# A change to a kernel

A Trainium2 kernel in raw Bass. Each change is traced through the code before it is run; then its result is given, and at the end why.

## The inputs

From the reference program:

~~~python
kernel_name = 'mk_pixart_resid_d1_seqx_r4_71a25c'
~~~

The reference program's inputs, by name, type and shape:

~~~text
x: float32 [4, 512, 512]
ctx_2048: float32 [4, 512, 512]
itok_B_779_1933: int32 [4]
L0_ffn_gate_w: float32 [8, 512]
L0_ffn_w1: float32 [8, 512, 352]
L0_ffn_w2: float32 [8, 352, 512]
L0_ffn_w3: float32 [8, 512, 352]
L0_ffn_sw1: float32 [512, 352]
L0_ffn_sw2: float32 [352, 512]
L0_ffn_sw3: float32 [512, 352]
~~~

## The kernel

This version passes the check below. Parts that the changes do not touch are left out, as marked.

~~~python
from contextlib import ExitStack
import numpy as np
import concourse.bass as bass
from concourse import mybir
ALU = mybir.AluOpType
ACT = mybir.ActivationFunctionType
AX = mybir.AxisListType
F32 = mybir.dt.float32
F32R = mybir.dt.float32r
BF16 = mybir.dt.bfloat16
I32 = mybir.dt.int32
U32 = mybir.dt.uint32
P = 128
EPS = 1e-5
HEADS = 8
DH = 64
SCALE = 1.0 / (DH ** 0.5 * float(np.log(20)))
def spread_blocks(sp, blocks, rows, landed):
    for a in range(4):
        sp.dma_start(blocks[a * 32:(a + 1) * 32], rows[:, bass.ts(a, P)]).then_inc(landed, 16)
def turn_blocks(nc, turned, blocks):
    return nc.vector.transpose(turned.rearrange("p c (i q) -> p q c i", q=4),
                               blocks.rearrange("p q (i c) -> p q c i", c=turned.shape[1]))
def part_sum(part):
    return 32 if part == 2 else 16
def load_part(sp, weights, part, w, landed):
    f = weights["f"][part]
    if part < 2:
        sp.dma_start(f[:, :, :], w.rearrange("(p c) h -> p c h", p=P)).then_inc(landed, 16)
        return
    m = f.shape[1] - 1
    H = w.shape[0]
    sp.dma_start(f[:, 0:m, :], w[0:m * P].rearrange("(m p) n -> p m n", p=P)).then_inc(landed, 16)
    sp.dma_start(f[0:H - m * P, m, :], w[m * P:H]).then_inc(landed, 16)
def split_high(nc, weights, part, p, made):
    f, hi = weights["f"][part], weights["hi"][p][part]
    if part < 2:
        nc.scalar.activation(hi[:, :, :], f[:, :, :], ACT.Copy).then_inc(made, 1)
        return
    m, r = f.shape[1] - 1, weights["last_rows"]
    nc.scalar.activation(hi[:, 0:m, :], f[:, 0:m, :], ACT.Copy).then_inc(made, 1)
    nc.scalar.activation(hi[0:r, m, :], f[0:r, m, :], ACT.Copy).then_inc(made, 1)
def split_low(nc, weights, part, p, made):
    f, hi, lo = weights["f"][part], weights["hi"][p][part], weights["lo"][p][part]
    if part < 2:
        nc.vector.tensor_tensor(lo[:, :, :], f[:, :, :], hi[:, :, :].bitcast(F32), ALU.subtract).then_inc(made, 1)
        return
    m, r = f.shape[1] - 1, weights["last_rows"]
    nc.vector.tensor_tensor(lo[:, 0:m, :], f[:, 0:m, :], hi[:, 0:m, :].bitcast(F32), ALU.subtract).then_inc(made, 1)
    nc.vector.tensor_tensor(lo[0:r, m, :], f[0:r, m, :], hi[0:r, m, :].bitcast(F32), ALU.subtract).then_inc(made, 1)
def attention_block(nc, ctx, dims, dram, keep):
    B, C, L = dims["B"], dims["C"], dims["L"]
    NH = B * HEADS
    NT = B * C // P
    KC = L // P
    def sb(name, shape, dt=F32):
        return ctx.enter_context(nc.sbuf_tensor(name, shape, dt))
    def sem(name):
        return ctx.enter_context(nc.semaphore(name))
    x1, xt = keep["x1"], keep["xt"]
    ident, ones_f = keep["ident"], keep["ones_f"]
    gate_t, logits_t, weights = keep["gate_t"], keep["logits_t"], keep["weights"]
    E, H = dims["E"], dims["H"]
    xd = [sb(f"xd{p}", [P, L]) for p in range(2)]
    kd = [sb(f"kd{p}", [P, L]) for p in range(2)]
    k_rows = [sb(f"k_rows{p}", [P, 4, P]) for p in range(2)]
    q_f = sb("q_f", [DH, L])
    q_hi = [sb(f"q_hi{p}", [P, L], F32R) for p in range(2)]
    q_lo = [sb(f"q_lo{p}", [P, L], F32R) for p in range(2)]
    k_hl = [sb(f"k_hl{p}", [P, L], F32R) for p in range(2)]
    k_h1 = [sb(f"k_h1{p}", [P, L], F32R) for p in range(2)]
    v_t = [sb(f"v_t{p}", [P, KC, 3, DH]) for p in range(2)]
    probs = [sb(f"probs{p}", [P, KC, L]) for p in range(2)]
    diag = sb("diag", [P, KC, P], F32R)
    numer = sb("numer", [P, L])
    sums_t = sb("sums_t", [P, L])
    recip_col = sb("recip_col", [P, L // 32])
    recip = sb("recip", [P, L])
    attn = sb("attn", [P, L])
    x_hat = [sb(f"x_hat{p}", [P, L]) for p in range(2)]
    x_blocks = [sb(f"x_blocks{p}", [P, 4, P]) for p in range(2)]
    x_turned = sb("x_turned", [P, KC, P])
    gate_sb = sb("gate_sb", [E, L])
    neg_ident = sb("neg_ident", [P, P])
    ones_r = sb("ones_r", [P, P], F32R)
    zeros_f = sb("zeros_f", [P, L])
    stats = [sb(f"stats{p}", [P, 6]) for p in range(2)]
    mv = [sb(f"mv{p}", [P, 2]) for p in range(2)]
    rstd = [sb(f"rstd{p}", [P, 2]) for p in range(2)]
    var_e = sb("var_e", [P, 1])
    minus_half = sb("minus_half", [P, 1])
    stats2 = sb("stats2", [P, 6])
    mv2 = sb("mv2", [P, 2])
    rstd2 = sb("rstd2", [P, 2])
    qmax = [sb(f"qmax{p}", [P, KC]) for p in range(2)]
    len_i = sb("len_i", [P, B], I32)
    len_f = sb("len_f", [P, B])
    len_ln = sb("len_ln", [P, B])
    s_pair = sb("s_pair", [P, NH // 2])
    ps_max = ctx.enter_context(nc.psum_tensor("ps_max", [P, 2, L], F32))
    ps_s = ctx.enter_context(nc.psum_tensor("ps_s", [P, KC, L], F32))
    ps_o = [ctx.enter_context(nc.psum_tensor(f"ps_o{p}", [P, L], F32)) for p in range(2)]
    len_landed = sem("len_landed")
    x1_landed = sem("x1_landed")
    x_landed = [sem(f"x_landed{p}") for p in range(2)]
    k_landed = [sem(f"k_landed{p}") for p in range(2)]
# ... lines 107 to 118 left out
    qhi_made = sem("qhi_made")
    khi_made = sem("khi_made")
    kh1_made = sem("kh1_made")
    qf_made = sem("qf_made")
    qlo_made = sem("qlo_made")
    klo_made = sem("klo_made")
    max_ready = sem("max_ready")
    max_taken = sem("max_taken")
    diag_made = sem("diag_made")
    row_ready = sem("row_ready")
    row_made = sem("row_made")
    v_made = sem("v_made")
    s_ready = sem("s_ready")
    exp_done = sem("exp_done")
    pv_done = sem("pv_done")
    numer_made = sem("numer_made")
    sums_turned = sem("sums_turned")
    recip_made = sem("recip_made")
    attn_made = sem("attn_made")
    x1_made = sem("x1_made")
    stats2_raw = sem("stats2_raw")
    stats2_made = sem("stats2_made")
    rstd2_made = sem("rstd2_made")
    xhat_made = sem("xhat_made")
    xhat_stored = sem("xhat_stored")
    blocks_landed = sem("blocks_landed")
    blocks_turned = sem("blocks_turned")
    xt_made = sem("xt_made")
    gate_landed = sem("gate_landed")
    gate_turned = sem("gate_turned")
    gate_made = sem("gate_made")
    logits_ready = sem("logits_ready")
    logits_made = sem("logits_made")
    w_landed = [sem(f"shared_w{n}_landed") for n in (1, 3, 2)]
    whi_made = sem("shared_whi_made")
    wlo_made = sem("shared_wlo_made")
    pool_passed, act_passed, dve_passed, sp_passed = (sem(f"{e}_passed") for e in ("pool", "act", "dve", "sp"))
    x_rows = dram["x"].rearrange("b (h d) l -> (b h) d l", d=DH)
    c_rows = dram["ctx"].rearrange("b (h d) l -> (b h) d l", d=DH)
    xn_rows = dram["xn"]
    k_pairs = dram["ctx"].rearrange("b (i g j) (a f) -> (b i) a j g f", g=4, j=32, a=4)
    head_rows = [slice(0, DH), slice(DH, P)]
    def within(i, p, ahead=0):
        return not isinstance(i, int) or 0 <= 2 * i + p + ahead < NH
    block = ctx.enter_context(nc.Block("attention"))
    @block.sync
    def _(sp):
        def load(i, b):
            for p in range(2):
                if not isinstance(i, int) or i >= 1:
                    heads = 2 * i + (p - 1)
                    if not isinstance(i, int):
                        heads = sp.snap(heads)
                    sp.wait_ge(klo_made, heads)
                    sp.wait_ge(qlo_made, heads)
                    sp.wait_ge(kh1_made, heads)
                    sp.sem_inc(sp_passed, 1)
                for half in head_rows:
                    sp.dma_start(xd[p][half, :], x_rows[2 * i + p]).then_inc(x_landed[p], 16)
                for half in head_rows:
                    sp.dma_start(kd[p][half, :], c_rows[2 * i + p]).then_inc(k_landed[p], 16)
            if not isinstance(i, int) or i >= 2:
                pairs = i - 1 if isinstance(i, int) else sp.snap(i - 1)
                sp.wait_ge(v_made, pairs)
                sp.sem_inc(sp_passed, 1)
            for a in range(4):
                sp.dma_start(k_rows[b][a * 32:(a + 1) * 32, :, :], k_pairs[i, a]).then_inc(rows_landed[b], 16)
        def store(t, b):
            made, turned = t + 1, t - 1
            if not isinstance(t, int):
                made, turned = sp.snap(made), sp.snap(turned)
            sp.wait_ge(xhat_made, made)
            if not isinstance(t, int):
                sp.sem_inc(sp_passed, 1)
            if not isinstance(t, int) or t >= 2:
                sp.wait_ge(blocks_turned, turned)
            if not isinstance(t, int):
                sp.sem_inc(sp_passed, 1)
            spread_blocks(sp, x_blocks[b], x_hat[b], blocks_landed)
            sp.dma_start(xn_rows[bass.ts(t, P), :], x_hat[b][:, :]).then_inc(xhat_stored, 16)
        def load_x1(tiles):
            rows = dram["x"].rearrange("b (t p) l -> p (b t) l", p=P)
            sp.dma_start(x1[:, tiles, :], rows[:, tiles]).then_inc(x1_landed, 16)
        load(0, 0)
        sp.dma_start(len_i[:, :], dram["lengths"].partition_broadcast(P)).then_inc(len_landed, 16)
        sp.dma_start(gate_sb[:, :], dram["gate"]).then_inc(gate_landed, 16)
        load_x1(slice(0, NT // 2))
        load(1, 1)
        sp.wait_ge(consts_made, 1)
        sp.dma_start(xn_rows[NT * P:NT * P + P, :], zeros_f[:, :]).then_inc(pad_stored, 16)
        sp.dma_start(dram["out"][NT * P:NT * P + P, :], zeros_f[:, :]).then_inc(pad_stored, 16)
        load(2, 0)
        load_x1(slice(NT // 2, NT))
        load(3, 1)
        for i in range(4, 6):
            load(i, i % 2)
            store(i - 4, i % 2)
        with sp.Fori(1, (NT - 4) // 2) as k:
            for b in range(2):
                load(k * 2 + (4 + b), b)
                store(k * 2 + b, b)
        for n, w in enumerate((dram["sw1"], dram["sw3"], dram["sw2"])):
            load_part(sp, weights, n, w, w_landed[n])
        for t in range(NT - 4, NT):
            store(t, t % 2)
        sp.wait_ge(xhat_stored, 16 * NT)
        sp.wait_ge(pad_stored, 32)
    @block.gpsimd
    def _(pool):
        nc.gpsimd.memset(ident[:, :], 0.0).then_inc(ident_zero, 1)
        pool.wait_ge(ident_zero, 1)
        nc.gpsimd.affine_select(out=ident[:, :], in_=ident[:, :], compare_op=ALU.not_equal, fill=1.0, base=0,
                                pattern=[[-1, P]], channel_multiplier=1).then_inc(ident_made, 1)
        nc.gpsimd.memset(minus_half[:, :], -0.5).then_inc(ident_zero, 1)
        pool.wait_ge(ident_zero, 2)
        def inverse_sigma(made, count, mean_var, out):
            nc.gpsimd.tensor_scalar(var_e[:, :], mean_var[:, 1:2], EPS, None, ALU.add).then_inc(rstd_step, 1)
            pool.wait_ge(rstd_step, count * 2 + 1)
            nc.gpsimd.tensor_tensor(out[:, 0:1], var_e[:, :], minus_half[:, :], ALU.pow).then_inc(rstd_step, 1)
            pool.wait_ge(rstd_step, count * 2 + 2)
            pool.sem_inc(pool_passed, 1)
            nc.gpsimd.tensor_scalar(out[:, 1:2], mean_var[:, 0:1], out[:, 0:1], -1.0, ALU.mult,
                                    ALU.mult).then_inc(made, 1)
        def queries(i, p, calls):
            pool.wait_ge(stats_made, 2 * i + p + 1)
            pool.sem_inc(pool_passed, 1)
            inverse_sigma(rstd_made, calls, mv[p], rstd[p])
            pool.wait_ge(rstd_made, 2 * i + p + 1)
            pool.wait_ge(khi_made, 2 * i + p + 1)
            nc.gpsimd.tensor_tensor(k_hl[p][DH:P, :], kd[p][DH:P, :], k_hl[p][DH:P, :].bitcast(F32),
                                    ALU.subtract).then_inc(klo_made, 1)
# ... lines 250 to 260 left out
        def add_attention(i):
            pool.wait_ge(attn_made, i + 1)
            nc.gpsimd.tensor_tensor(x1[:, i, :], x1[:, i, :], attn[:, :], ALU.add).then_inc(x1_made, 1)
            pool.wait_ge(x1_made, i + 1)
            pool.sem_inc(pool_passed, 1)
        def tile_sigma(t, calls):
            if not isinstance(t, int) or t >= 1:
                pool.wait_ge(xhat_made, t)
            pool.wait_ge(stats2_made, t + 1)
            pool.sem_inc(pool_passed, 1)
            inverse_sigma(rstd2_made, calls, mv2, rstd2)
        for n in range(3):
            queries(n // 2, n % 2, n)
        def pair(i, calls):
            later = within(i, 0, 3)
            if later:
                queries(i + 1, 1, calls)
            if isinstance(i, int) and i == 1:
                pool.wait_ge(x1_landed, 32)
            if not isinstance(i, int) or i >= 1:
                add_attention(i - 1)
            if within(i, 0, 4):
                queries(i + 2, 0, calls + 1)
            if not isinstance(i, int) or i >= 1:
                tile_sigma(i - 1, calls + 2 if within(i, 0, 4) else calls + 1 if later else calls)
        pair(0, 3)
        pair(1, 5)
# ... lines 288 to 295 left out
    def _(act):
        def highs(i, p):
            act.wait_ge(k_landed[p], 32 * (i + 1))
            if not isinstance(i, int) or i >= 1:
                act.wait_ge(s_ready, 2 * (2 * i + p - 1))
            nc.scalar.activation(k_hl[p][:, :], kd[p][:, :], ACT.Copy).then_inc(khi_made, 1)
            act.wait_ge(rstd_made, 2 * i + p + 1)
            act.wait_ge(x_landed[p], 32 * (i + 1))
            nc.scalar.activation(q_hi[p][:, :], xd[p][:, :], ACT.Identity, scale=rstd[p][:, 0:1],
                                 bias=rstd[p][:, 1:2]).then_inc(qhi_made, 1)
            nc.scalar.activation(k_h1[p][0:DH, :], kd[p][0:DH, :], ACT.Copy).then_inc(kh1_made, 1)
        def max_row(i, p):
            act.wait_ge(row_ready, 2 * i + p + 1)
            nc.scalar.activation(q_lo[p][DH:DH + 1, :], ps_max[DH:DH + 1, 0, :], ACT.Copy).then_inc(row_made, 1)
        def exponents(i, p):
            if not isinstance(i, int) or i >= 1:
                act.wait_ge(pv_done, 2 * i + p - 1)
            for half in range(2):
                c = slice(half * KC // 2, (half + 1) * KC // 2)
                act.wait_ge(s_ready, 2 * (2 * i + p) + half + 1)
                act.sem_inc(act_passed, 1)
                nc.scalar.activation(probs[p][:, c, :], ps_s[:, c, :], ACT.Exp,
                                     scale=s_pair[:, bass.ts(i, 1)]).then_inc(exp_done, 1)
        def numerators(i, p):
            act.wait_ge(pv_done, 2 * i + p + 1)
            if not isinstance(i, int) or i >= 1:
                act.wait_ge(attn_made, i)
            rows = head_rows[p]
            nc.scalar.activation(numer[rows, :], ps_o[p][rows, :], ACT.Copy).then_inc(numer_made, 1)
        def tile_norm(t, b):
            act.wait_ge(rstd2_made, t + 1)
            if not isinstance(t, int) or t >= 1:
                act.wait_ge(xhat_stored, 16 * t)
                act.wait_ge(blocks_landed, 64 * t)
            nc.scalar.activation(x_hat[b][:, :], x1[:, bass.ts(t, 1), :].rearrange("p o l -> p (o l)"), ACT.Identity,
                                 scale=rstd2[:, 0:1], bias=rstd2[:, 1:2]).then_inc(xhat_made, 1)
        def tile_copy(t):
            act.wait_ge(blocks_turned, t + 1)
            nc.scalar.activation(xt[:, :, bass.ts(t, P)], x_turned[:, :, :], ACT.Copy).then_inc(xt_made, 1)
        def step(i, p, b):
            if within(i, p, -1):
                numerators(*((i - 1, 1) if p == 0 else (i, 0)))
            if within(i, p, 1):
                exponents(*((i, 1) if p == 0 else (i + 1, 0)))
            if within(i, p, 3):
                highs(*((i + 1, 1) if p == 0 else (i + 2, 0)))
            if within(i, p, 2):
                max_row(i + 1, p)
            if p == 0 and within(i, p, -4):
                tile_norm(i - 2, b)
            if p and within(i, p, -7):
                tile_copy(i - 3)
        def weights_high(part):
            act.wait_ge(w_landed[part], part_sum(part))
            split_high(nc, weights, part, 0, whi_made)
        act.wait_ge(consts_made, 1)
        highs(0, 0)
        act.wait_ge(len_cast, 1)
        nc.scalar.activation(len_ln[:, :], len_f[:, :], ACT.Ln).then_inc(len_logged, 1)
        highs(0, 1)
        act.wait_ge(gate_turned, 1)
        nc.scalar.activation(gate_t[:, :, :], ps_o[1][:, 0:KC * E].rearrange("p (c e) -> p c e", c=KC),
                             ACT.Copy).then_inc(gate_made, 1)
        max_row(0, 0)
        act.wait_ge(scale_made, 1)
        exponents(0, 0)
        highs(1, 0)
        max_row(0, 1)
        for i in range(4):
            step(i, 0, i % 2)
            step(i, 1, i % 2)
        with act.Fori(0, (NT - 6) // 2) as k:
            for b in range(2):
                step(k * 2 + (4 + b), 0, b)
                step(k * 2 + (4 + b), 1, b)
        step(NT - 2, 0, 0)
        step(NT - 2, 1, 0)
        weights_high(0)
        step(NT - 1, 0, 1)
        weights_high(1)
        step(NT - 1, 1, 1)
        weights_high(2)
        numerators(NT - 1, 1)
        tile_norm(NT - 2, 0)
        tile_copy(NT - 3)
        def logits(q):
            act.wait_ge(logits_ready, q + 1)
            nc.scalar.activation(logits_t[:, bass.ts(q, L)], ps_max[0:E, q % 2, :], ACT.Copy).then_inc(logits_made, 1)
        logits(0)
        tile_copy(NT - 2)
        tile_norm(NT - 1, 1)
        for q in range(1, dims["early_logits"]):
            logits(q)
        tile_copy(NT - 1)
    @block.vector
    def _(dve):
        nc.vector.memset(zeros_f[:, :], 0.0).then_inc(consts_made, 1)
        nc.vector.memset(ones_f[:, :], 1.0)
        for b in range(2):
            last = nc.vector.memset(v_t[b][:, :, 1, :], 1.0)
        last.then_inc(consts_made, 1)
        dve.wait_ge(consts_made, 2)
        nc.vector.tensor_copy(ones_r[:, :], ones_f[:, :])
        for p in range(2):
            nc.vector.tensor_copy(q_lo[p][DH:96, :], zeros_f[DH:96, :])
            nc.vector.tensor_copy(k_h1[p][DH:96, :], zeros_f[DH:96, :]).then_inc(consts_made, 1)
        dve.wait_ge(consts_made, 4)
        for p in range(2):
            nc.vector.tensor_scalar(k_h1[p][DH:DH + 1, :], zeros_f[DH:DH + 1, :], 1.0, None,
                                    ALU.add).then_inc(consts_made, 1)
        dve.wait_ge(ident_made, 1)
        nc.vector.tensor_scalar(neg_ident[:, :], ident[:, :], -1.0, None, ALU.mult).then_inc(consts_made, 1)
        def head_stats(i, p):
            dve.wait_ge(x_landed[p], 32 * (i + 1))
            nc.vector.bn_stats(stats[p][:, :], xd[p][:, :]).then_inc(stats_raw, 1)
            if not isinstance(i, int) or i >= 1:
                dve.wait_ge(rstd_made, 2 * i + p - 1)
            dve.wait_ge(stats_raw, 2 * i + p + 1)
            dve.sem_inc(dve_passed, 1)
            nc.vector.bn_aggr(mv[p][:, :], stats[p][:, :]).then_inc(stats_made, 1)
        def values(i, b, turns):
            dve.wait_ge(rows_landed[b], 64 * (turns + 1))
            if not isinstance(i, int) or i >= 2:
                dve.wait_ge(pv_done, 2 * i - 2)
            for p in range(2):
                last = nc.vector.transpose(v_t[b][:, :, 2 * p, :].rearrange("p c (g j) -> p g c j", g=2),
                                           k_rows[b][:, 2 * p:2 * p + 2, :].rearrange("p g (j c) -> p g c j", c=KC))
            last.then_inc(v_made, 1)
        def take_max(i, p, half):
            dve.wait_ge(max_ready, 2 * (2 * i + p) + half + 1)
            nc.vector.tensor_reduce(qmax[p][:, 2 * half:2 * half + 2], ps_max[:, :, :], AX.X,
                                    ALU.max).then_inc(max_taken, 1)
        def spread_max(i, p):
            dve.wait_ge(max_taken, 2 * (2 * i + p) + 2)
            if not isinstance(i, int) or i >= 1 or p:
                dve.wait_ge(row_ready, 2 * i + p)
            nc.vector.tensor_tensor(diag[:, :, :], neg_ident[:, :].unsqueeze(1).to_broadcast([P, KC, P]),
                                    qmax[p][:, :].unsqueeze(2).to_broadcast([P, KC, P]),
                                    ALU.mult).then_inc(diag_made, 1)
        def turn_sums(i, p):
            dve.wait_ge(pv_done, 2 * i + p + 1)
            if not isinstance(i, int) or i >= 1:
                dve.wait_ge(recip_made, 2 * i - 1)
            nc.vector.transpose(sums_t[head_rows[p], :], ps_o[p][head_rows[1 - p], :]).then_inc(sums_turned, 1)
        def normalize(i):
            dve.wait_ge(sums_turned, 2 * i + 2)
            nc.vector.reciprocal(recip_col[:, :],
                                 sums_t[:, :].rearrange("p (b c) -> p b c", c=32)[:, :, 0]).then_inc(recip_made, 1)
            dve.wait_ge(recip_made, 2 * i + 1)
            nc.vector.transpose(recip[:, :],
                                recip_col[:, :].unsqueeze(2).to_broadcast([P, L // 32, 32])).then_inc(recip_made, 1)
            dve.wait_ge(recip_made, 2 * i + 2)
            dve.wait_ge(numer_made, 2 * i + 2)
            if not isinstance(i, int) or i >= 1:
                dve.wait_ge(x1_made, i)
            nc.vector.tensor_tensor(attn[:, :], numer[:, :], recip[:, :], ALU.mult).then_inc(attn_made, 1)
        def tile_stats(t):
            dve.wait_ge(x1_made, t + 1)
            if not isinstance(t, int) or t >= 1:
                dve.wait_ge(rstd2_made, t)
            nc.vector.bn_stats(stats2[:, :], x1[:, t, :]).then_inc(stats2_raw, 1)
            dve.wait_ge(stats2_raw, t + 1)
            dve.sem_inc(dve_passed, 1)
            nc.vector.bn_aggr(mv2[:, :], stats2[:, :]).then_inc(stats2_made, 1)
        def tile_turn(t, b):
            dve.wait_ge(blocks_landed, 64 * (t + 1))
            if not isinstance(t, int) or t >= 1:
                dve.wait_ge(xt_made, t)
            turn_blocks(nc, x_turned[:, :, :], x_blocks[b]).then_inc(blocks_turned, 1)
        head_stats(0, 0)
        head_stats(0, 1)
        dve.wait_ge(len_landed, 16)
        nc.vector.tensor_copy(len_f[:, :], len_i[:, :]).then_inc(len_cast, 1)
        take_max(0, 0, 0)
        take_max(0, 0, 1)
        spread_max(0, 0)
        dve.wait_ge(len_logged, 1)
        nc.vector.tensor_scalar(s_pair[:, :].rearrange("p (b h) -> p b h", b=B),
                                len_ln[:, :].unsqueeze(2).to_broadcast([P, B, HEADS // 2]), SCALE, None,
                                ALU.mult).then_inc(scale_made, 1)
        values(0, 0, 0)
        head_stats(1, 0)
        take_max(0, 1, 0)
        take_max(0, 1, 1)
        spread_max(0, 1)
        def step(i, p, b, turns):
            if within(i, p, -1):
                turn_sums(*((i - 1, 1) if p == 0 else (i, 0)))
            if within(i, p, 2):
                take_max(i + 1, p, 0)
            if within(i, p, 3):
                head_stats(*((i + 1, 1) if p == 0 else (i + 2, 0)))
            if within(i, p, 2):
                take_max(i + 1, p, 1)
                spread_max(i + 1, p)
            if p and within(i, p, 1):
                values(i + 1, 1 - b, turns + b)
            if p and within(i, p, -2):
                tile_stats(i - 1)
            if p and within(i, p, -7):
                tile_turn(i - 3, 1 - b)
            if p == 0 and within(i, p, -1):
                normalize(i - 1)
        for i in range(4):
            step(i, 0, i % 2, i // 2)
            step(i, 1, i % 2, i // 2)
        with dve.Fori(0, (NT - 6) // 2) as k:
            for b in range(2):
                step(k * 2 + (4 + b), 0, b, k + 2)
                step(k * 2 + (4 + b), 1, b, k + 2)
        def weights_low(part):
            dve.wait_ge(whi_made, part + 1)
            split_low(nc, weights, part, 0, wlo_made)
        step(NT - 2, 0, 0, NT // 2 - 1)
        step(NT - 2, 1, 0, NT // 2 - 1)
        step(NT - 1, 0, 1, NT // 2 - 1)
        weights_low(0)
        step(NT - 1, 1, 1, NT // 2 - 1)
        weights_low(1)
        turn_sums(NT - 1, 1)
        tile_turn(NT - 3, 1)
        normalize(NT - 1)
        tile_turn(NT - 2, 0)
        tile_stats(NT - 1)
        dve.wait_ge(whi_made, 4)
        weights_low(2)
        tile_turn(NT - 1, 1)
    @block.tensor
    def _(pe):
        def max_scores(i, p, half):
            pe.wait_ge(klo_made, 2 * i + p + 1)
            pe.wait_ge(qhi_made, 2 * i + p + 1)
            if half or p or not isinstance(i, int) or i >= 1:
                pe.wait_ge(max_taken, 2 * (2 * i + p) + half)
            if half == 0 and (p or not isinstance(i, int) or i >= 1):
                pe.wait_ge(row_made, 2 * i + p)
            for j in range(2):
                last = nc.tensor.matmul(ps_max[:, j, :], q_hi[p][:, bass.ts(2 * half + j, P)], k_hl[p][:, :],
                                        start=True, stop=True)
            last.then_inc(max_ready, 1)
        def spread_row(i, p):
            pe.wait_ge(diag_made, 2 * i + p + 1)
            nc.tensor.matmul(ps_max[:, 0, :], ones_r[:, :], diag[:, :, :], start=True,
                             stop=True).then_inc(row_ready, 1)
        def chunk_keys(k, c, rows):
            return k[0:rows, c:L:KC]
        def scores_high(i, p):
            if p or not isinstance(i, int) or i >= 1:
                pe.wait_ge(exp_done, 2 * (2 * i + p))
            for c in range(KC):
                nc.tensor.matmul(ps_s[:, c, :], chunk_keys(k_hl[p], c, P), q_hi[p][:, :], start=True, stop=False)
        def scores_low(i, p):
            pe.wait_ge(row_made, 2 * i + p + 1)
            pe.wait_ge(kh1_made, 2 * i + p + 1)
            pe.wait_ge(qlo_made, 2 * i + p + 1)
            for c in range(KC):
                last = nc.tensor.matmul(ps_s[:, c, :], chunk_keys(k_h1[p], c, 96), q_lo[p][0:96, :],
                                        start=False, stop=True)
                if c % 2:
                    last.then_inc(s_ready, 1)
        def weigh_values(i, p, b, chunks):
            for c in chunks:
                if c == 0:
                    pe.wait_ge(v_made, i + 1)
                    if not isinstance(i, int) or i >= 1:
                        pe.wait_ge(numer_made, 2 * i + p - 1)
                        pe.wait_ge(sums_turned, 2 * i + p - 1)
# ... lines 563 to 568 left out
            if KC - 1 in chunks:
                last.then_inc(pv_done, 1)
        def step(i, p, b, turns):
            following = (i, 1) if p == 0 else (i + 1, 0)
            if within(i, p, 1):
                scores_high(*following)
            if within(i, p, 2):
                max_scores(i + 1, p, 0)
            if within(i, p, 1):
                scores_low(*following)
            weigh_values(i, p, b, [0])
            if within(i, p, 2):
                max_scores(i + 1, p, 1)
            weigh_values(i, p, b, [1, 2, 3])
            if within(i, p, 2):
                spread_row(i + 1, p)
        pe.wait_ge(ident_made, 1)
# ... lines 586 to 609 left out
        for q in range(dims["early_logits"]):
# ... lines 611 to 613 left out
            for c in range(KC):
                last = nc.tensor.matmul(ps_max[0:E, q % 2, :], gate_t[:, c, :], xt[:, c, bass.ts(q, L)], start=c == 0,
                                        stop=c == KC - 1)
            last.then_inc(logits_ready, 1)
def experts_block(nc, ctx, dims, dram, keep):
    T, L, E, H = dims["T"], dims["L"], dims["E"], dims["H"]
    NT = T // P
    GROUP = 2 * P
    NS = T // GROUP
    NX = 2 * T // GROUP + E - 1
    KC = L // P
    MH = -(-H // P)
    HR = [min(P, H - m * P) for m in range(MH)]
    assert NS == 8 and NX % 2 == 1 and KC == 4 and MH == 3 and E == 8
    def sb(name, shape, dt=F32):
        return ctx.enter_context(nc.sbuf_tensor(name, shape, dt))
    def ps(name, shape, dt=F32):
        return ctx.enter_context(nc.psum_tensor(name, shape, dt))
    def sem(name):
        return ctx.enter_context(nc.semaphore(name))
# ... lines 634 to 645 left out
    y_sb = [sb(f"y_sb{j}", [P, L]) for j in range(2)]
    x_blocks = [xt[:, b, 0:2 * L].rearrange("p (j q f) -> p j q f", j=2, q=4) for b in range(2)]
    x_turned = [xt[:, 2 + b, 0:KC * GROUP].rearrange("p (c t) -> p c t", c=KC) for b in range(2)]
    slots_in = [sb(f"slots_in{p}", [P, 2, 2], U32) for p in range(2)]
# ... lines 650 to 657 left out
    either = sb("either", [P, NT, E], BF16)
# ... lines 659 to 663 left out
    before = sb("before", [P, E])
# ... lines 665 to 687 left out
    S = {n: sem(n) for n in names}
    x_landed = [sem(f"rows_landed{p}") for p in range(2)]
    blocks_landed = [sem(f"blocks_landed{p}") for p in range(2)]
    w_landed = [S["w1_landed"], S["w3_landed"], S["w2_landed"]]
    out, xn, slot_table = dram["out"], dram["xn"], dram["slots"]
    block = ctx.enter_context(nc.Block("experts"))
    LAST = NS + NX - 1
    def at_least(v, bound):
        return not isinstance(v, int) or v >= bound
    def at_most(v, bound):
        return not isinstance(v, int) or v <= bound
    def run(eng, step, between=None):
        for G in range(2):
            step(G, G)
            if between is not None and G == 0:
                between()
        with eng.Fori(1, (NS - 2) // 2) as k:
# ... lines 705 to 714 left out
    def _(sp):
        def load(k, w, parts):
            for part in parts:
                if k is not None and at_least(k, 2):
                    if part < 2:
                        sp.wait_ge(S["upper_lo_made"], 2 * k - 3 + part)
                    else:
                        sp.wait_ge(S["lower_lo_made"], 2 * k - 2)
                load_part(sp, weights, part, w[part], w_landed[part])
        def load_group(s, parts):
            e = sp.value_load(group_e[0:1, bass.ds(s, 1)], min_val=0, max_val=E - 1)
            load(s + 1, [dram["w1"][e], dram["w3"][e], dram["w2"][e]], parts)
        def store(t):
            sp.wait_ge(S["y_taken"], t + 1)
            sp.dma_start(out[bass.ts(t, P), :], x1[:, t, :]).then_inc(S["out_stored"], 16)
        def spread(s, h, p):
            sp.wait_ge(x_landed[p], 32 * (h + 1))
            if at_least(s, 2):
                sp.wait_ge(S["turned"], 2 * (s - 1))
            else:
                sp.wait_ge(S["xlo_made"], 2 * NS)
            if not isinstance(s, int):
                sp.sem_inc(S["sp_passed"], 1)
            for j in range(2):
                spread_blocks(sp, x_blocks[p][:, j], x_rows[:, 2 * p + j, :], blocks_landed[p])
        with sp.Fori(0, NS - 2) as t:
            store(t)
        sp.wait_ge(S["group_made"], 1)
        load_group(0, (0, 1, 2))
        for t in range(NS - 2, 2 * NS - 4):
            store(t)
        spread(0, 0, 0)
        spread(1, 0, 1)
        load_group(1, (0, 1))
        for t in range(2 * NS - 4, 2 * NS - 2):
            store(t)
        load_group(2, (0, 1))
        spread(2, 1, 0)
        for t in range(2 * NS - 2, 2 * NS):
            store(t)
        load_group(1, (2,))
        with sp.Fori(0, (NX - 3) // 2) as k:
# ... lines 757 to 763 left out
    def _(pool):
# ... lines 765 to 781 left out
        for i in range(NT):
            for j in range(2):
                nc.gpsimd.indirect_dma_start(
                    slot_table, bass.IndirectOffsetOnAxis(ap=dest[:, j, i:i + 1], axis=0), entry[:, i, j, :],
                    None).then_inc(S["table_filled"], 16)
        pool.wait_ge(S["table_filled"], 16 * 2 * NT)
        pool.dma_start(table[:, :, :], table_dram).then_inc(S["table_landed"], 16)
        pool.wait_ge(S["table_landed"], 16)
        def slots_for(s, slots, made):
            if not isinstance(s, int):
                pool.sem_inc(S["gather_passed"], 1)
            nc.gpsimd.tensor_copy(slots[:, :, :], table[:, bass.ts(s, 2), :]).then_inc(made, 1)
        def fetch(s, h, p):
            if at_least(s, 2):
                pool.wait_ge(blocks_landed[p], 128 * h)
            slots_for(s, slots_in[p], S["ins_made"])
            pool.wait_ge(S["ins_made"], s + 1)
            pool.sem_inc(S["gather_passed"], 1)
            for j in range(2):
                nc.gpsimd.indirect_dma_start(
                    x_rows[:, 2 * p + j, :], None, xn,
                    bass.IndirectOffsetOnAxis(ap=slots_in[p][:, j, 0:1], axis=0)).then_inc(x_landed[p], 16)
        def add(s, p):
            for j in range(2):
                pool.wait_ge(S["y_taken"], 2 * (NS + s) + j + 1)
                if j or at_least(s, 1):
                    pool.wait_ge(S["add_done"], 16 * (2 * s + j))
                pool.sem_inc(S["gather_passed"], 1)
                nc.gpsimd.indirect_dma_start(
                    out, bass.IndirectOffsetOnAxis(ap=slots_out[p][:, j, 0:1], axis=0), y_sb[j][:, :], None,
                    compute_op=ALU.add).then_inc(S["add_done"], 16)
        def step(s, p, h):
            add(s, p)
            if at_most(s, NX - 5):
                fetch(s + 4, h + 2, p)
            if at_most(s, NX - 3):
                pool.wait_ge(S["add_done"], 32 * (s + 1))
                slots_for(s + 2, slots_out[p], S["outs_made"])
# ... lines 820 to 834 left out
    def _(act):
        def split_x(G, b, j, s=None):
            if at_least(G, 2):
                act.wait_ge(S["hu_ready"], 3 * (G - 1))
            if s is None:
                source = xt[:, :, bass.ds(G * GROUP + j * P, P)]
            else:
                act.wait_ge(S["turned"], 2 * s + j + 1)
                source = x_turned[b][:, :, bass.ts(j, P)]
            nc.scalar.activation(x_hi[b][:, :, bass.ts(j, P)], source, ACT.Copy).then_inc(S["xhi_made"], 1)
        def gate(G, m):
            act.wait_ge(S["hu_ready"], 3 * G + m + 1)
            if at_least(G, 1):
                act.wait_ge(S["gf_made"], 3 * G + m - 2)
            nc.scalar.activation(silu[0:HR[m], m, :], ps_h[m][0:HR[m], 0, :], ACT.Silu).then_inc(S["silu_made"], 1)
        def weight_y(G, s, p):
            for j in range(2):
                act.wait_ge(S["y_ready"], 2 * G + j + 1)
                act.wait_ge(S["outs_made"], s + 1)
                if at_least(s, 1):
                    act.wait_ge(S["add_done"], 16 * (2 * s - 1 + j))
                nc.scalar.activation(y_sb[j][:, :], ps_y[j][:, :], ACT.Copy,
                                     scale=slots_out[p][:, j, 1:2].bitcast(F32)).then_inc(S["y_taken"], 1)
        def upper_high(k, p, part):
            act.wait_ge(S["hu_ready"], 3 * (k + (NS - 2)))
            act.wait_ge(w_landed[part], 16 * k)
            split_high(nc, weights, part, p, S["upper_hi_made"])
        def lower_high(k, p):
            act.wait_ge(S["y_ready"], 2 * (k + (NS - 2)))
            act.wait_ge(w_landed[2], 32 * k)
            split_high(nc, weights, 2, p, S["lower_hi_made"])
# ... lines 866 to 868 left out
        for n, q in enumerate(range(dims["early_logits"], T // L)):
            act.wait_ge(S["logits_ready"], n + 1)
            nc.scalar.activation(logits_t[:, bass.ts(q, L)], ps_y[n % 2][0:E, :], ACT.Copy).then_inc(S["logits_made"], 1)
        act.wait_ge(S["logits_turned"], 1)
        nc.scalar.activation(e_neg[:, :, :], ps_r[:, 0, :].rearrange("p (i e) -> p i e", e=E), ACT.Exp,
# ... lines 874 to 876 left out
        def step(G, b, s=None, h=None):
            routed_2 = s is not None and at_least(s, -2) and at_most(s, NX - 3)
            if routed_2:
                upper_high(s + 3, 1 - b, 0)
                upper_high(s + 3, 1 - b, 1)
            if at_most(G, LAST - 1):
                gate(G + 1, 0)
            if s is not None and at_least(s, 0):
                weight_y(G, s, b)
            if s is None:
                for j in range(2):
                    split_x(G + 2, b, j)
            elif routed_2:
                for j in range(2):
                    split_x(G + 2, b, j, s + 2)
            if s is not None and at_least(s, -1) and at_most(s, NX - 2):
                lower_high(s + 2, b)
            if at_most(G, LAST - 1):
                gate(G + 1, 1)
                gate(G + 1, 2)
        run(act, step)
    @block.vector
    def _(dve):
        def split_x(G, b, j, s=None):
            dve.wait_ge(S["xhi_made"], 2 * G + j + 1)
            source = xt[:, :, bass.ds(G * GROUP + j * P, P)] if s is None else x_turned[b][:, :, bass.ts(j, P)]
            nc.vector.tensor_tensor(x_lo[b][:, :, bass.ts(j, P)], source, x_hi[b][:, :, bass.ts(j, P)].bitcast(F32),
                                    ALU.subtract).then_inc(S["xlo_made"], 1)
        def turn(s, h, p):
            dve.wait_ge(blocks_landed[p], 128 * (h + 1))
            for j in range(2):
                turn_blocks(nc, x_turned[p][:, :, bass.ts(j, P)], x_blocks[p][:, j]).then_inc(S["turned"], 1)
        def hidden(G, m):
            r = HR[m]
            dve.wait_ge(S["silu_made"], 3 * G + m + 1)
            nc.vector.tensor_tensor(g_f[0:r, m, :], silu[0:r, m, :], ps_h[m][0:r, 1, :],
                                    ALU.mult).then_inc(S["gf_made"], 1)
            dve.wait_ge(S["gf_made"], 3 * G + m + 1)
            if at_least(G, 1):
                dve.wait_ge(S["y_ready"], 2 * G)
            nc.vector.tensor_copy(g_hi[0:r, m, :], g_f[0:r, m, :]).then_inc(S["ghi_made"], 1)
            dve.wait_ge(S["ghi_made"], 3 * G + m + 1)
            nc.vector.tensor_tensor(g_lo[0:r, m, :], g_f[0:r, m, :], g_hi[0:r, m, :].bitcast(F32),
                                    ALU.subtract).then_inc(S["glo_made"], 1)
        def add_x1(G):
            for j in range(2):
                dve.wait_ge(S["y_ready"], 2 * G + j + 1)
                t = G * 2 + j
                nc.vector.tensor_tensor(x1[:, t, :], ps_y[j][:, :], x1[:, t, :], ALU.add).then_inc(S["y_taken"], 1)
        def upper_low(k, p, part):
            dve.wait_ge(S["upper_hi_made"], 2 * k - 1 + part)
            split_low(nc, weights, part, p, S["upper_lo_made"])
        def lower_low(k, p):
            dve.wait_ge(S["lower_hi_made"], 2 * k)
            split_low(nc, weights, 2, p, S["lower_lo_made"])
# ... lines 932 to 970 left out
            def routed(ins):
                steps[0] += 1
                ins.then_inc(S["route_step"], 1)
                dve.wait_ge(S["route_step"], steps[0])
# ... lines 975 to 1001 left out
        def step(G, b, s=None, h=None):
            routed_2 = s is not None and at_least(s, -2) and at_most(s, NX - 3)
            if routed_2:
                upper_low(s + 3, 1 - b, 0)
                upper_low(s + 3, 1 - b, 1)
            if routed_2:
                turn(s + 2, h + 1, b)
            if s is None or not at_least(s, 0):
                add_x1(G)
            if at_most(G, LAST - 1):
                hidden(G + 1, 0)
            if s is None:
                for j in range(2):
                    split_x(G + 2, b, j)
            elif routed_2:
                for j in range(2):
                    split_x(G + 2, b, j, s + 2)
            if s is not None and at_least(s, -1) and at_most(s, NX - 2):
                lower_low(s + 2, b)
            if at_most(G, LAST - 1):
                hidden(G + 1, 1)
                hidden(G + 1, 2)
# ... lines 1024 to 1032 left out
    def _(pe):
# ... lines 1034 to 1049 left out
        def down(G, k, p):
# ... lines 1051 to 1053 left out
            for j in range(2):
                if at_least(G, 1):
                    pe.wait_ge(S["y_taken"], 2 * G + j - 1)
                for m in range(MH):
                    pe.wait_ge(S["glo_made"], 3 * G + m + 1)
                    r, tokens = HR[m], bass.ts(j, P)
                    nc.tensor.matmul(ps_y[j][:, :], g_hi[0:r, m, tokens], hi[0:r, m, :], start=m == 0, stop=False)
                    nc.tensor.matmul(ps_y[j][:, :], g_hi[0:r, m, tokens], lo[0:r, m, :], start=False, stop=False)
# ... lines 1062 to 1065 left out
        for n, q in enumerate(range(dims["early_logits"], T // L)):
            for c in range(KC):
                last = nc.tensor.matmul(ps_y[n % 2][0:E, :], gate_t[:, c, :], xt[:, c, bass.ts(q, L)], start=c == 0,
                                        stop=c == KC - 1)
            last.then_inc(S["logits_ready"], 1)
        pe.wait_ge(S["logits_made"], late)
        for i in range(NT):
            last = nc.tensor.transpose(ps_r[:, 0, i * E:(i + 1) * E], logits_t[:, bass.ts(i, P)], ident[0:E, 0:E])
        last.then_inc(S["logits_turned"], 1)
        up(0, 0, range(MH), None, 0)
        def count_ranks():
            pe.wait_ge(S["either_made"], 1)
            pe.wait_ge(S["upper_made"], 1)
            pe.wait_ge(S["consts_set"], 1)
            by_expert = either[:, :, :].rearrange("p i e -> p e i")
            nc.tensor.matmul(ps_r[:, 1, :], upper[:, :], by_expert, start=True, stop=True)
            nc.tensor.matmul(ps_r[:, 2, :], ones_b[:, :], by_expert, start=True, stop=True).then_inc(S["ranks_ready"], 1)
        def step(G, b, s=None, h=None):
            routed, routed_1 = s is not None and at_least(s, 0), s is not None and at_least(s, -1)
            set_1 = (s + 2, b) if routed_1 else (None, 0)
            if at_most(G, LAST - 1):
                up(G + 1, 1 - b, [0], *set_1)
            if isinstance(G, int) and G == 0:
                count_ranks()
            down(G, *((s + 1, 1 - b) if routed else (None, 0)))
            if at_most(G, LAST - 1):
                up(G + 1, 1 - b, [1, 2], *set_1)
        run(pe, step)
def build(nc, ins, out):
    x = ins["x"]
    B, C, L = x.shape
    E, _, H = ins["L0_ffn_w1"].shape
    T = B * C
    NT = T // P
    NX = 2 * T // (2 * P) + E - 1
    dims = {"B": B, "C": C, "L": L, "T": T, "E": E, "H": H, "routed_scale": 2.5, "early_logits": 3}
    dram = {
# ... lines 1103 to 1105 left out
        "xn": nc.dram_tensor("xn", (T + P, L), F32, kind="Internal").ap(),
        "slots": nc.dram_tensor("slots", (NX * 2 * P, 2), U32, kind="Internal").ap(),
    }
    with ExitStack() as common:
        def sb(name, shape, dt=F32):
            return common.enter_context(nc.sbuf_tensor(name, shape, dt))
        keep = {"x1": sb("x1", [P, NT, L]), "xt": sb("xt", [P, L // P, T]), "ident": sb("ident", [P, P]),
                "ones_f": sb("ones_f", [P, P]), "gate_t": sb("gate_t", [P, L // P, E])}
        rows = sb("x_rows", [P, 4, L])
        keep["x_rows"] = rows
        keep["logits_t"] = rows[0:E, :, :].rearrange("e q l -> e (q l)")
        KC, MH = L // P, -(-H // P)
        shapes = ((1, KC, H), (3, KC, H), (2, MH, L))
# ... lines 1119 to 1124 left out
_INS = ['x', 'ctx_2048', 'itok_B_779_1933', 'L0_ffn_gate_w', 'L0_ffn_w1', 'L0_ffn_w2', 'L0_ffn_w3', 'L0_ffn_sw1',
        'L0_ffn_sw2', 'L0_ffn_sw3']
def kernel(**inputs):
# ... lines 1128 to 1131 left out
    for name in _INS:
        a = np.ascontiguousarray(inputs[name])
        arrays[f"in_{name}_dram"] = a
        aps[name] = nc.dram_tensor(f"in_{name}_dram", a.shape, mybir.dt.from_np(a.dtype), kind="ExternalInput").ap()
    shape = inputs["x"].shape
    rows = shape[0] * shape[1]
    out = nc.dram_tensor("out_0_dram", (rows + P, shape[2]), F32, kind="ExternalOutput").ap()
    build(nc, aps, out)
    r = _run(nc, [arrays], core_ids=[0])
    return r.results[0]["out_0_dram"][:rows].reshape(shape)
~~~

## The check

Each version is built for the chip and then run in the instruction-level simulator with its race detector on. The run must end, and the outputs must be finite and agree with the reference within bounds. A version can fail by a data race, a semaphore race, a deadlock, NaN or inf, wrong values, a read of memory that it has not written, or a refusal by the build. The simulator fills memory that was never written with NaN and refuses most reads of bytes that still belong to an earlier tile.

## Change 1, to the kernel above

~~~diff
--- before.py
+++ after.py
@@ -77,7 +77,7 @@
     recip_col = sb("recip_col", [P, L // 32])
     recip = sb("recip", [P, L])
     attn = sb("attn", [P, L])
-    x_hat = [sb(f"x_hat{p}", [P, L]) for p in range(2)]
+    x_hat = [sb(f"x_hat{p}", [P, L]) for p in range(3)]
     x_blocks = [sb(f"x_blocks{p}", [P, 4, P]) for p in range(2)]
     x_turned = sb("x_turned", [P, KC, P])
     gate_sb = sb("gate_sb", [E, L])
@@ -183,7 +183,7 @@
                 sp.sem_inc(sp_passed, 1)
             for a in range(4):
                 sp.dma_start(k_rows[b][a * 32:(a + 1) * 32, :, :], k_pairs[i, a]).then_inc(rows_landed[b], 16)
-        def store(t, b):
+        def store(t, b, rows):
             made, turned = t + 1, t - 1
             if not isinstance(t, int):
                 made, turned = sp.snap(made), sp.snap(turned)
@@ -194,8 +194,8 @@
                 sp.wait_ge(blocks_turned, turned)
             if not isinstance(t, int):
                 sp.sem_inc(sp_passed, 1)
-            spread_blocks(sp, x_blocks[b], x_hat[b], blocks_landed)
-            sp.dma_start(xn_rows[bass.ts(t, P), :], x_hat[b][:, :]).then_inc(xhat_stored, 16)
+            spread_blocks(sp, x_blocks[b], x_hat[rows], blocks_landed)
+            sp.dma_start(xn_rows[bass.ts(t, P), :], x_hat[rows][:, :]).then_inc(xhat_stored, 16)
         def load_x1(tiles):
             rows = dram["x"].rearrange("b (t p) l -> p (b t) l", p=P)
             sp.dma_start(x1[:, tiles, :], rows[:, tiles]).then_inc(x1_landed, 16)
@@ -212,15 +212,15 @@
         load(3, 1)
         for i in range(4, 6):
             load(i, i % 2)
-            store(i - 4, i % 2)
+            store(i - 4, i % 2, i % 2)
         with sp.Fori(1, (NT - 4) // 2) as k:
             for b in range(2):
                 load(k * 2 + (4 + b), b)
-                store(k * 2 + b, b)
+                store(k * 2 + b, b, b)
         for n, w in enumerate((dram["sw1"], dram["sw3"], dram["sw2"])):
             load_part(sp, weights, n, w, w_landed[n])
         for t in range(NT - 4, NT):
-            store(t, t % 2)
+            store(t, t % 2, 2 if t == NT - 1 else t % 2)
         sp.wait_ge(xhat_stored, 16 * NT)
         sp.wait_ge(pad_stored, 32)
     @block.gpsimd
@@ -324,7 +324,7 @@
             nc.scalar.activation(numer[rows, :], ps_o[p][rows, :], ACT.Copy).then_inc(numer_made, 1)
         def tile_norm(t, b):
             act.wait_ge(rstd2_made, t + 1)
-            if not isinstance(t, int) or t >= 1:
+            if not isinstance(t, int) or t >= 1 and b < 2:
                 act.wait_ge(xhat_stored, 16 * t)
                 act.wait_ge(blocks_landed, 64 * t)
             nc.scalar.activation(x_hat[b][:, :], x1[:, bass.ts(t, 1), :].rearrange("p o l -> p (o l)"), ACT.Identity,
@@ -374,16 +374,16 @@
         step(NT - 1, 0, 1)
         weights_high(1)
         step(NT - 1, 1, 1)
+        numerators(NT - 1, 1)
         weights_high(2)
-        numerators(NT - 1, 1)
         tile_norm(NT - 2, 0)
-        tile_copy(NT - 3)
         def logits(q):
             act.wait_ge(logits_ready, q + 1)
             nc.scalar.activation(logits_t[:, bass.ts(q, L)], ps_max[0:E, q % 2, :], ACT.Copy).then_inc(logits_made, 1)
         logits(0)
+        tile_copy(NT - 3)
+        tile_norm(NT - 1, 2)
         tile_copy(NT - 2)
-        tile_norm(NT - 1, 1)
         for q in range(1, dims["early_logits"]):
             logits(q)
         tile_copy(NT - 1)
@@ -488,14 +488,14 @@
             if within(i, p, 2):
                 take_max(i + 1, p, 1)
                 spread_max(i + 1, p)
-            if p and within(i, p, 1):
-                values(i + 1, 1 - b, turns + b)
+            if p == 0 and within(i, p, -1):
+                normalize(i - 1)
             if p and within(i, p, -2):
                 tile_stats(i - 1)
             if p and within(i, p, -7):
                 tile_turn(i - 3, 1 - b)
-            if p == 0 and within(i, p, -1):
-                normalize(i - 1)
+            if p and within(i, p, 1):
+                values(i + 1, 1 - b, turns + b)
         for i in range(4):
             step(i, 0, i % 2, i // 2)
             step(i, 1, i % 2, i // 2)
@@ -511,12 +511,12 @@
         step(NT - 1, 0, 1, NT // 2 - 1)
         weights_low(0)
         step(NT - 1, 1, 1, NT // 2 - 1)
+        turn_sums(NT - 1, 1)
+        normalize(NT - 1)
         weights_low(1)
-        turn_sums(NT - 1, 1)
         tile_turn(NT - 3, 1)
-        normalize(NT - 1)
+        tile_stats(NT - 1)
         tile_turn(NT - 2, 0)
-        tile_stats(NT - 1)
         dve.wait_ge(whi_made, 4)
         weights_low(2)
         tile_turn(NT - 1, 1)
~~~

### Trace

1. The hunks, in order.
 - `x_hat` goes from two to three `[P, L]` F32 buffers, 2 KiB more per partition.
 - `store(t, b, rows)` takes the source index `rows` separately; `x_blocks[b]` is still the target. The semaphores are `blocks_landed` and `xhat_stored`.
 - The calls to `store`: early and loop calls pass `rows` equal to `b`; the tail passes 2 for t = NT - 1.
 - `tile_norm`: the waits on `xhat_stored` and `blocks_landed` are skipped when b is 2.
 - Scalar tail: `numerators(NT - 1, 1)` moves before `weights_high(2)`; `tile_copy(NT - 3)` moves after `logits(0)`; `tile_norm(NT - 1, 2)` moves before `tile_copy(NT - 2)`.
 - Vector `step`: `normalize` moves up, `values` moves to the end.
 - Vector tail: `turn_sums` and `normalize(NT - 1)` move before `weights_low(1)`; `tile_stats(NT - 1)` moves before `tile_turn(NT - 2, 0)`.

2. Sizes. `assert NS == 8` with GROUP = 256 gives T = 2048, so NT = 16. `KC == 4` gives L = 512. The new buffer costs 2048 bytes per partition. Several allocations are left out (1119 to 1124 among other places), so the total cannot be formed; the growth is small.

3. `x_hat[2]` operands. The only writer is `tile_norm(15, 2)`, an SBUF activation of the same shape as before. The only readers are in `store(15, 1, 2)`, after `sp.wait_ge(xhat_made, made)` with made = 16. That count needs all sixteen `tile_norm` calls, so the read follows the write. The condition `not isinstance(t, int) or t >= 1 and b < 2` groups as intended: a symbolic t still waits, and besides t = 0, which skipped before too, only t = 15 with b = 2 skips.

4. Vector `step`. Can `values(i + 1)` at the end of `step(i, 1)` starve another engine in a circle? At i = 5, `tile_stats(4)` needs `x1_made` 5, from `add_attention(4)`, which needs `attn_made` 5. That comes from `normalize(4)` in `step(5, 0)`, already past. Pool first does `queries(6, 1)`, whose `khi_made` comes from `highs(6, 1)`; that waits for `s_ready` 24, the end of `scores_low(5, 1)`, which the tensor queue issues in its step (5, 0), before it needs `v_made` 7.
 `tile_turn(2)` needs `blocks_landed` 192 from `store(2)`, issued after `load(6)`. That load waits `v_made` 5, while `values(5)` belonged to `step(4, 1)` and gives 6. No circle shows in the printed lines. `normalize` runs only for p = 0 and the three others only for p = 1, so its move changes no actual order.

5. Scalar and Vector tail, deadlock question. Scalar `numerators(15, 1)` needs `pv_done` 32 and `attn_made` 15; the latter is `normalize(14)` in Vector `step(15, 0)`. Vector `normalize(15)` needs `numer_made` 32 and `x1_made` 15; Scalar reaches the numerator after `tile_copy(12)`, which needs `blocks_turned` 13, and `tile_turn(12)` is inside Vector `step(15, 1)`, earlier. `weights_low(1)` needs `whi_made` 2, produced before Scalar `step(15, 1)`.
 `tile_turn(13, 1)` needs `blocks_landed` 896, from `store(13)` after `tile_norm(13)` in Scalar `step(15, 0)`, and `xt_made` 13, from `tile_copy(12)`. `tile_stats(15)` needs `x1_made` 16 and `rstd2_made` 15, neither of which needs `tile_turn(14)`. These close; the Pool's tail lines are left out (288 to 295).

6. Logits. Before `logits(0)` the number of `xt_made` increments is now 13 instead of 14. Three early groups of 512 tokens use tiles 0 to 11. The waits are on lines 611 to 613, left out, so the exact constant is not visible. The data needed is covered.

7. `x_blocks` contents. `store(15)` writes `x_blocks[1]`, last read by `tile_turn(13, 1)`. Its wait is `blocks_turned` at t - 1 = 14, and that count is reached when `tile_turn(13)` completes. The overwrite itself is ordered.

8. `blocks_landed` counts. It is one semaphore for both block buffers. `spread_blocks` issues four DMAs of 16 each, so a tile adds 64. Vector waits `dve.wait_ge(blocks_landed, 64 * (t + 1))` in `tile_turn(t, b)`. For t = 14 the threshold is 960, meant to be stores 0 to 14. Can increments of `store(15)` contribute to it?
 In the kernel before the change, `tile_norm(15, 1)` waited `blocks_landed` 960 before it raised `xhat_made` to 16, so `store(15)` issued nothing until all of store 14 had landed. That wait is now skipped.

9. Other paths that could keep `store(15)` behind the landing of store 14.
 - SP: `store(15)` waits `xhat_made` 16 and `blocks_turned` 14. The second means `tile_turn(13)` only, not `tile_turn(14)`.
 - Scalar: before `tile_norm(15, 2)` come `tile_norm(14, 0)`, which waits `blocks_landed` 896; `logits(0)`; and `tile_copy(13)`, which waits `blocks_turned` 14. `tile_copy(14)`, needing `blocks_turned` 15, is now after it.
 - `rstd2_made` 16: `tile_sigma(15)` waits `xhat_made` 15 and `stats2_made` 16. Vector does `tile_stats(15)` before `tile_turn(14, 0)`, so neither implies that tile 14's blocks landed.
 - SP queue order: store 15's DMAs are issued after store 14's. The Trainium skill, on its DMA page, states that completion is not FIFO per issuing engine and that two DMAs in flight on one semaphore can fill each other's count. Issue order therefore gives nothing.

10. The numbers. After store 13 the count is 896. With stores 14 and 15 both in flight the total can reach 1024, and 960 can be made of, for instance, 48 from store 14 and 16 from store 15. `tile_turn(14, 0)` then reads `x_blocks[0]` while one 32-partition piece has not landed. The same ambiguity makes that transpose's read unordered against the DMA write, so a data race is the consequence of the semaphore race.

11. `xhat_stored`. The only later wait is `sp.wait_ge(xhat_stored, 16 * NT)`, which is the total 256 and needs every store. `tile_norm(14, 0)` waits 224 before `store(14)` exists. `tile_turn(15, 1)` waits 1024, the full total of `blocks_landed`. Only the 960 threshold is ambiguous.

12. Weighing. The third buffer removes the data reason for the skipped wait, but that wait also kept one tile's increments at a time on `blocks_landed`. No printed line restores this for tiles 14 and 15. The ambiguity follows from the ordering, whatever the timing. Deadlock is not indicated and space cannot be decided. The forecast is a semaphore race at `tile_turn(NT - 2, 0)`, with a data race on `x_blocks[0]` as the next likely report.

Verdict before the run: it fails with a semaphore race (chance of passing: 6 in 100).

### Result

The version failed with a semaphore race.

~~~text
SemaphoreRace: SP (I-372) increments semaphore 144:blocks_landed from 960 to 976 and is not ordered after DVE (I-1759)'s wait for it >= 960, which can be met by SP (I-365) (incremented it to 912), SP (I-366) (incremented it to 928), SP (I-367) (incremented it to 944), SP (I-368) (incremented it to 960) and also by SP (I-366) (incremented it to 928), SP (I-367) (incremented it to 944), SP (I-368) (incremented it to 960) and this update: on hardware the wait may pass after either.
~~~

## Trying a fix

Steps 8 to 10 found this fault. The wait for 960 is `tile_turn(14, 0)`; I-365 to I-368 are store 14's block DMAs, and I-372 is the last of store 15's. A repair must keep store 15's increments off `blocks_landed`; its own semaphore keeps the intended overlap.

~~~diff
--- before.py
+++ after.py
@@ -143,4 +143,5 @@
     xhat_stored = sem("xhat_stored")
     blocks_landed = sem("blocks_landed")
+    last_landed = sem("last_landed")
     blocks_turned = sem("blocks_turned")
     xt_made = sem("xt_made")
@@ -195,5 +196,5 @@
             if not isinstance(t, int):
                 sp.sem_inc(sp_passed, 1)
-            spread_blocks(sp, x_blocks[b], x_hat[rows], blocks_landed)
+            spread_blocks(sp, x_blocks[b], x_hat[rows], last_landed if rows == 2 else blocks_landed)
             sp.dma_start(xn_rows[bass.ts(t, P), :], x_hat[rows][:, :]).then_inc(xhat_stored, 16)
         def load_x1(tiles):
@@ -459,5 +460,8 @@
             nc.vector.bn_aggr(mv2[:, :], stats2[:, :]).then_inc(stats2_made, 1)
         def tile_turn(t, b):
-            dve.wait_ge(blocks_landed, 64 * (t + 1))
+            if isinstance(t, int) and t == NT - 1:
+                dve.wait_ge(last_landed, 64)
+            else:
+                dve.wait_ge(blocks_landed, 64 * (t + 1))
             if not isinstance(t, int) or t >= 1:
                 dve.wait_ge(xt_made, t)
~~~

`blocks_landed` now ends at 960, all from stores 0 to 14, and the four DMAs of store 15 give `last_landed` exactly the 64 that `tile_turn(15, 1)` awaits. Both waits are full totals. `xhat_stored` needs no change, since its last wait is the full 256. The cost is one more semaphore; the total in use is not visible. The left-out waits before the early logits could still hide a fault, but a pass is likely. Chance of passing: 88 in 100.

The patched version passed the check.

The pass confirms that store 15's increments were the fault. One reading was wrong: "I-372 is the last of store 15's" should say the first, since it starts from 960, the count on which store 14 ends. "A repair must keep store 15's increments off `blocks_landed`" is too strict: they may stay there if they are ordered after the wait for 960, or after the increments of store 14 which that wait counts, as the wait before the change ordered them. The patch cures the fault; the patched version was not run on a chip. It gives up no overlap and no part of the change, only one more semaphore.

## Why change 1 failed

A wait for at least a count proves a DMA has landed only if no unordered increment can fill the count. The Trainium skill's DMA page agrees: completion is not FIFO per issuing engine. Before the change, the Scalar wait ahead of `tile_norm(15, 1)` kept the two stores apart.

On a chip, `tile_turn(14, 0)` could transpose a piece of `x_blocks[0]` still holding tile 12's rows, giving wrong values (not run).

The trace in hindsight. The forecast was right. Steps 8, 9 and 10 decide the case, and they hold: step 8 asks whether store 15 can feed the threshold, step 9 rules out the other orderings, and step 10's split of 48 and 16 is the message's alternative. The data race named in step 10 was not reported, and the patched version does not have it. Step 6 left the constant of the logits waits to left-out lines, step 5 left the Pool tail to them, and step 2 could not form the space total. The patched version keeps the moves and the third buffer and passes, which settles those doubts, the ones of steps 5 and 6 for the simulator only.

To carry over. When an extra buffer lets a wait be dropped, check whether that wait also kept two stores from being in flight on one DMA semaphore; if a reader waits for a partial total, recount which DMAs can now supply it.
